# A change to a kernel

A Trainium2 kernel in Tile for eight cores. Each change is traced through the code before it is run; then its result is given, and at the end why.

## The inputs

From the reference program:

~~~python
kernel_name = 'mk_macaron_d1_jaxref_r4_f91575'
~~~

The reference program's inputs, by name, type and shape, before any split over the cores:

~~~text
L0_attn_x: bfloat16 [8, 1024, 256]
L0_attn_W_kv: bfloat16 [256, 64]
L0_attn_g_kv: bfloat16 [64]
L0_attn_W_kdec: bfloat16 [64, 256]
L0_attn_W_vdec: bfloat16 [64, 256]
L0_attn_W_q: bfloat16 [256, 128]
L0_attn_W_qdec: bfloat16 [128, 256]
L0_attn_W_krope: bfloat16 [256, 512]
L0_attn_W_qrope: bfloat16 [128, 512]
L0_attn_W_o: bfloat16 [256, 256]
L0_ffn_W: bfloat16 [256, 256]
L0_ffn_b: bfloat16 [256]
L0_ffn_R: bfloat16 [8, 256]
L0_ffn_A: bfloat16 [8, 16, 256]
L0_ffn_B: bfloat16 [8, 256, 16]
~~~

## The kernel

This version passes the check below.

~~~python
import ml_dtypes
import numpy as np
import concourse.bass as bass
from concourse import mybir
ACT = mybir.ActivationFunctionType
ALU = mybir.AluOpType
AX = mybir.AxisListType
F32 = mybir.dt.float32
BF = mybir.dt.bfloat16
T = 1024
D = 256
NH = 16
NT = 8
QB = 256
NB = 4
E = 8
SCALE = 1.0 / float(np.sqrt(48.0))
REC_LO = 2.0 ** -60
REC_HI = 2.0 ** 60
GROUPS = [list(range(8))]
def input_shard_spec():
    return {"L0_attn_x": (("core_a", "core_b", "hbm"), None, None)}
def _table():
    inv = 1.0 / 10000.0 ** (np.arange(0, 32, 2, dtype=np.float32) / 32)
    fr = np.outer(np.arange(T, dtype=np.float32), inv)
    tab = np.concatenate([np.cos(fr), np.cos(fr), -np.sin(fr), np.sin(fr)], -1)
    return np.ascontiguousarray(
        tab.reshape(NT, 128, 64).transpose(1, 0, 2).reshape(128, NT * 64)
    ).astype(ml_dtypes.bfloat16)
def kernel(tc, ins, outs):
    nc = tc.nc
    PE, V, S, G, SP = nc.tensor, nc.vector, nc.scalar, nc.gpsimd, nc.sync
    out = outs[0]
    x = ins["L0_attn_x"]
    g = {k.replace("L0_attn_", "").replace("L0_ffn_", "f"): v for k, v in ins.items()}
    S.preload_act_table_set("natural_log_exp_and_others")
    tab_d = nc.inline_tensor(_table(), name="rope_tab")
    tb_d = nc.inline_tensor(
        np.tile(-4e-6 * np.arange(8, dtype=np.float32), (128, 1)), name="tb_tab"
    )
    from contextlib import ExitStack
    with ExitStack() as es:
        cpool = es.enter_context(tc.sbuf_pool(name="const", bufs=1))
        wpool = es.enter_context(tc.sbuf_pool(name="work", bufs=3))
        ppool = es.enter_context(tc.sbuf_pool(name="probs", bufs=6))
        ps_s = es.enter_context(tc.psum_pool(name="ps_s", bufs=2))
        ps_a = es.enter_context(tc.psum_pool(name="ps_a", bufs=1))
        ps_m = es.enter_context(tc.psum_pool(name="ps_m", bufs=3))
        def ct(shape, dt, name):
            return cpool.tile(shape, dt, name=name)
        def wt(shape, dt, name):
            return wpool.tile(shape, dt, name=name, tag=name)
        def mbank(dt):
            return ps_m.tile([128, 512 if dt == F32 else 1024], dt, name="m", tag="m")
        ident = ct([128, 128], BF, "ident")
        G.memset(ident[:], 1.0)
        G.affine_select(
            ident[:], ident[:], pattern=[[1, 128]], compare_op=ALU.is_equal,
            fill=0.0, base=0, channel_multiplier=-1,
        )
        x_sb = ct([128, NT, D], BF, "x_sb")
        def load_x(b, eng):
            eng.dma_start(
                out=x_sb[:, 2 * b : 2 * b + 2, :],
                in_=x[0, b * QB : (b + 1) * QB, :].rearrange("(t p) d -> p t d", p=128),
            )
        load_x(0, SP)
        w_ld = ct([128, 2, 256], BF, "w_ld")
        SP.dma_start(out=w_ld[:], in_=g["fW"].rearrange("(c p) d -> p c d", p=128))
        a_ld = ct([128, 256], BF, "a_ld")
        SP.dma_start(out=a_ld[:], in_=g["fA"].rearrange("e r d -> (e r) d"))
        r_ld = ct([8, 256], BF, "r_ld")
        SP.dma_start(out=r_ld[:], in_=g["fR"][:, :])
        load_x(1, SP)
        tb = ct([128, 8], F32, "tb")
        G.dma_start(out=tb[:], in_=tb_d[:])
        b_ld = ct([128, 2, E, 16], BF, "b_ld")
        for c in range(2):
            S.dma_start(
                out=b_ld[:, c, :, :],
                in_=g["fB"][:, c * 128 : (c + 1) * 128, :].rearrange("e p r -> p e r"),
            )
        bias_row = ct([128, 512], BF, "bias_row")
        V.memset(bias_row[:], 0.0)
        SP.dma_start(out=bias_row[0:1, 0:256], in_=g["fb"].rearrange("(o d) -> o d", o=1))
        SP.dma_start(out=bias_row[0:1, 256:512], in_=g["fb"].rearrange("(o d) -> o d", o=1))
        wq = ct([128, 2, 128], BF, "wq")
        SP.dma_start(out=wq[:], in_=g["W_q"].rearrange("(c p) d -> p c d", p=128))
        wkv = ct([128, 2, 64], BF, "wkv")
        SP.dma_start(out=wkv[:], in_=g["W_kv"].rearrange("(c p) d -> p c d", p=128))
        gkv = ct([64, 1], BF, "gkv")
        G.dma_start(out=gkv[:], in_=g["g_kv"].rearrange("(p o) -> p o", o=1))
        wkd_l = ct([64, 512], BF, "wkd_l")
        G.dma_start(out=wkd_l[:, 0:256], in_=g["W_kdec"][:, :])
        G.dma_start(out=wkd_l[:, 256:512], in_=g["W_vdec"][:, :])
        wkr = ct([128, 2, 512], BF, "wkr")
        SP.dma_start(out=wkr[:], in_=g["W_krope"].rearrange("(c p) d -> p c d", p=128))
        tab = ct([128, NT, 64], BF, "tab")
        SP.dma_start(out=tab[:].rearrange("p t d -> p (t d)"), in_=tab_d[:])
        wqr = ct([128, 512], BF, "wqr")
        G.dma_start(out=wqr[:], in_=g["W_qrope"][:, :])
        wqd = ct([128, 256], BF, "wqd")
        G.dma_start(out=wqd[:], in_=g["W_qdec"][:, :])
        load_x(2, SP)
        load_x(3, SP)
        wo = ct([128, 2, 256], BF, "wo")
        SP.dma_start(out=wo[:], in_=g["W_o"].rearrange("(c p) o -> p c o", p=128))
        ones_row = ct([128, 128], BF, "ones_row")
        V.memset(ones_row[:], 0.0)
        V.memset(ones_row[0:1, :], 0.5)
        eps5 = ct([128, 1], F32, "eps5")
        V.memset(eps5[:], 1e-5)
        eps6 = ct([128, 1], F32, "eps6")
        V.memset(eps6[:], 1e-6)
        x1 = ct([128, NT, D], BF, "x1")
        qP = ct([128, 8, T], BF, "qP")
        kP = ct([128, 8, T], BF, "kP")
        gkvf = ct([64, 1], F32, "gkvf")
        G.tensor_copy(gkvf[:], gkv[:])
        vaug = ct([128, NT, NH, 32], BF, "vaug")
        G.memset(vaug[:, :, :, 16:32], 1.0)
        tms = {}
        for nm in "kq":
            for par in range(2):
                t_ = ct([128, 16, 64], BF, f"tm{nm}{par}")
                G.memset(t_[:, :, 48:64], 0.0)
                tms[nm, par] = t_
        kvs = []
        for par in range(2):
            t_ = ct([128, 2, 128], BF, f"kvn{par}")
            G.memset(t_[:, :, 64:128], 0.0)
            kvs.append(t_)
        kvT = ct([128, T], BF, "kvT")
        qcT = ct([128, T], BF, "qcT")
        recs = ct([128, NB, 4, 2, 4], F32, "recs")
        bad_in = ct([128, 8, 8], BF, "bad_in")
        bad_i = ct([1, 1], mybir.dt.int32, "bad_i")
        ones_c = ct([128, 1], BF, "ones_c")
        V.memset(ones_c[:], 1.0)
        banks = [3]
        def need(n=1):
            while banks[0] < n:
                yield 0.1
            banks[0] -= n
        def free():
            banks[0] += 1
        wcat = ct([128, 2, 392], BF, "wcat")
        bT = ct([128, 256], BF, "bT")
        wkd = ct([128, 512], BF, "wkd")
        V.memset(wkd[64:128, :], 0.0)
        def prep_w():
            pts = []
            yield from need(2)
            for c in range(2):
                pt = mbank(BF)
                pts.append(pt)
                for oc in range(2):
                    PE.transpose(
                        pt[:, oc * 128 : oc * 128 + 128],
                        w_ld[:, oc, c * 128 : c * 128 + 128],
                        ident[:],
                    )
                PE.transpose(pt[:, 256:384], a_ld[:, c * 128 : c * 128 + 128], ident[:])
                PE.transpose(
                    pt[:, 384:392], r_ld[:, c * 128 : c * 128 + 128], ident[0:8, 0:8]
                )
            yield 0.6
            for c in range(2):
                S.copy(wcat[:, c, 256:392], pts[c][:, 256:392])
            for c in range(2):
                S.mul(wcat[:, c, 0:256], pts[c][:, 0:256], 0.5)
                free()
            yield 0.1
        def prep_b():
            yield from need()
            pt = mbank(BF)
            for oc in range(2):
                PE.transpose(
                    pt[:, oc * 128 : oc * 128 + 128],
                    b_ld[:, oc, :, :].rearrange("p e r -> p (e r)"),
                    ident[:],
                )
            yield 0.5
            S.mul(bT[:], pt[:, 0:256], 0.5)
            free()
            yield 0.1
        def prep_kd():
            G.tensor_scalar_mul(wkd[0:64, :], wkd_l[:], gkvf[:])
            yield 0.1
        def _ix(b, t):
            if isinstance(t, slice):
                return slice(2 * b + t.start, 2 * b + t.stop)
            return 2 * b + t
        def layernorm(xin, res):
            mv = wt([128, 2, 2], F32, "mv")
            sts = [wt([128, 6], F32, f"st{t}") for t in range(2)]
            for t in range(2):
                V.bn_stats(sts[t][:], xin(t))
            for t in range(2):
                V.bn_aggr(mv[:, t, :], sts[t][:])
            yield 1.0
            rs = wt([128, 2], F32, "rs")
            S.activation(rs[:], mv[:, :, 1], ACT.Ln, bias=eps5[:])
            S.activation(rs[:], rs[:], ACT.Exp, scale=-0.5)
            yield 0.6
            xn = wt([128, 2, D], BF, "xn")
            for t in range(2):
                V.tensor_scalar(
                    xn[:, t, :], xin(t), mv[:, t, 0:1], rs[:, t : t + 1],
                    op0=ALU.subtract, op1=ALU.mult,
                )
            yield 0.6
            yield from need()
            pt = mbank(BF)
            ptv = pt[:, 0:512].rearrange("p (t c k) -> p t c k", t=2, c=2)
            for t in range(2):
                for c in range(2):
                    PE.transpose(
                        ptv[:, t, c, :], xn[:, t, c * 128 : c * 128 + 128], ident[:]
                    )
            yield 0.6
            xt = wt([128, 2, 2, 128], BF, "xt")
            V.tensor_copy(xt[:], ptv)
            free()
            res.append(xt)
            yield 0.45
        def ffn(xin, dst):
            res = []
            yield from layernorm(xin, res)
            xt = res[0]
            yield from need()
            pa = mbank(F32)
            hl = pa[:, 0:272].rearrange("p (t c) -> p t c", t=2)
            pgt = pa[:, 272:400].bitcast(BF).rearrange("p (t k) -> p t k", t=2)
            for t in range(2):
                for c in range(2):
                    PE.matmul(
                        hl[:, t, :], xt[:, t, c, :], wcat[:, c, 256:392],
                        start=(c == 0), stop=(c == 1),
                    )
            yield 0.6
            lg = wt([128, 2, E], F32, "lg")
            m8 = wt([128, 2, E], F32, "m8")
            V.tensor_tensor(
                lg[:], hl[:, :, 128:136], tb[:].unsqueeze(1).to_broadcast([128, 2, E]),
                op=ALU.add,
            )
            yield 0.2
            for t in range(2):
                V.max(m8[:, t, :], lg[:, t, :])
            yield 0.25
            d = wt([128, 2, E], F32, "d")
            V.tensor_tensor(
                d[:], lg[:], m8[:, :, 0:1].to_broadcast([128, 2, E]), op=ALU.subtract
            )
            msk = wt([128, 2, E], F32, "msk")
            V.tensor_tensor(
                msk[:], lg[:], m8[:, :, 1:2].to_broadcast([128, 2, E]), op=ALU.is_ge
            )
            yield 0.25
            e = wt([128, 2, E], F32, "e")
            S.activation(e[:], d[:], ACT.Exp)
            yield 0.3
            em = wt([128, 2, E], F32, "em")
            V.tensor_tensor(em[:], e[:], msk[:], op=ALU.mult)
            ss = wt([128, 2], F32, "ss")
            V.reduce_sum(ss[:], e[:], axis=AX.X)
            yield 0.2
            s2 = wt([128, 2], F32, "s2")
            V.reduce_sum(s2[:], em[:], axis=AX.X)
            yield 0.2
            V.scalar_tensor_tensor(s2[:], ss[:], 1e-6, s2[:], op0=ALU.mult, op1=ALU.add)
            yield 0.2
            r = wt([128, 2], F32, "r")
            V.reciprocal(r[:], s2[:])
            yield 0.2
            gh = wt([128, 2, 128], BF, "gh")
            for t in range(2):
                V.scalar_tensor_tensor(
                    gh[:, t, :].rearrange("p (e r) -> p e r", e=E),
                    hl[:, t, 0:128].rearrange("p (e r) -> p e r", e=E),
                    r[:, t : t + 1],
                    em[:, t, :].unsqueeze(2).to_broadcast([128, E, 16]),
                    op0=ALU.mult, op1=ALU.mult,
                )
            yield from need()
            py = mbank(F32)
            PE.matmul(py[:], ones_row[:], bias_row[:], start=True, stop=False)
            for t in range(2):
                for c in range(2):
                    PE.matmul(
                        py[:, t * 256 : t * 256 + 256], xt[:, t, c, :], wcat[:, c, 0:256],
                        start=False, stop=False,
                    )
            yield 0.5
            for t in range(2):
                PE.transpose(pgt[:, t, :], gh[:, t, :], ident[:])
            yield 0.45
            ghT = wt([128, 2, 128], BF, "ghT")
            V.tensor_copy(ghT[:], pgt)
            free()
            yield 0.35
            for t in range(2):
                PE.matmul(
                    py[:, t * 256 : t * 256 + 256], ghT[:, t, :], bT[:],
                    start=False, stop=(t == 1),
                )
            yield 0.6
            V.tensor_tensor(
                dst, xin(slice(0, 2)), py[:].rearrange("p (t d) -> p t d", t=2), op=ALU.add
            )
            free()
            yield 0.8
        def rope(b, t, nm, xt):
            early = b < 2
            tt = 2 * b + t
            ts = slice(tt * 128, tt * 128 + 128)
            dstP = kP if nm == "k" else qP
            cosb = tab[:, tt, 0:32].unsqueeze(1).to_broadcast([128, 16, 32])
            sinb = (
                tab[:, tt, 32:64]
                .rearrange("p (s d) -> p s d", s=2)
                .unsqueeze(1)
                .to_broadcast([128, 16, 2, 16])
            )
            cp = S.copy if early else V.tensor_copy
            tm = tms[nm, tt % 2]
            yield from need()
            raw = mbank(F32)
            if nm == "k":
                for c in range(2):
                    PE.matmul(
                        raw[:], xt[:, t, c, :], wkr[:, c, :],
                        start=(c == 0), stop=(c == 1),
                    )
            else:
                PE.matmul(raw[:], qcT[:, ts], wqr[:], start=True, stop=True)
            yield 0.6
            m1 = wt([128, 512], BF, "m1")
            m2 = wt([128, 512], BF, "m2")
            if early:
                rw = wt([128, 512], BF, "rw")
                S.copy(rw[:], raw[:])
                free()
                yield 0.65
            else:
                rw = raw
            V.tensor_tensor(
                m1[:].rearrange("p (h d) -> p h d", d=32),
                rw[:].rearrange("p (h d) -> p h d", d=32),
                cosb, op=ALU.mult,
            )
            V.tensor_tensor(
                m2[:].rearrange("p (h s d) -> p h s d", s=2, d=16),
                rw[:].rearrange("p (h s d) -> p h s d", s=2, d=16)[:, :, ::-1, :],
                sinb, op=ALU.mult,
            )
            if not early:
                free()
            yield from need()
            pc = mbank(F32)
            if nm == "k":
                PE.matmul(pc[:], kvT[:, ts], wkd[:], start=True, stop=True)
            else:
                PE.matmul(pc[:, 0:256], qcT[:, ts], wqd[:], start=True, stop=True)
            yield 1.3
            (V if early else G).tensor_tensor(
                tm[:, :, 0:32],
                m1[:].rearrange("p (h d) -> p h d", d=32),
                m2[:].rearrange("p (h d) -> p h d", d=32),
                op=ALU.add,
            )
            cp(tm[:, :, 32:48], pc[:, 0:256].rearrange("p (h d) -> p h d", d=16))
            if nm == "k":
                cp(
                    vaug[:, tt, :, 0:16],
                    pc[:, 256:512].rearrange("p (h d) -> p h d", d=16),
                )
            free()
            yield (0.6 if early else 1.3)
            yield from need()
            pt = mbank(BF)
            ptv = pt[:].rearrange("p (x k) -> p x k", x=8)
            for p in range(8):
                PE.transpose(
                    ptv[:, p, :],
                    tm[:, 2 * p : 2 * p + 2, :].rearrange("p a e -> p (a e)"),
                    ident[:],
                )
            yield 0.9
            (S.copy if early and nm == "k" else V.tensor_copy)(dstP[:, :, ts], ptv)
            free()
            yield 0.8
        def proj(b):
            early = b < 2
            gapr = 1.3 if early else 2.0
            t0 = b * QB
            tok = slice(t0, t0 + QB)
            res = []
            yield from layernorm(lambda t: x1[:, _ix(b, t), :], res)
            xt = res[0]
            xtv = xt[:].rearrange("p t c k -> p c t k")
            yield from need()
            pq = mbank(F32)
            pk = pq[:, 256:384].rearrange("p (t k) -> p t k", t=2)
            pkt = pq[:, 384:512].bitcast(BF).rearrange("p (t k) -> p t k", t=2)
            for t in range(2):
                for c in range(2):
                    PE.matmul(
                        pk[:, t, :], xt[:, t, c, :], wkv[:, c, :],
                        start=(c == 0), stop=(c == 1),
                    )
            for c in range(2):
                PE.matmul(
                    pq[:, 0:256].rearrange("p (t k) -> p t k", t=2), wq[:, c, :], xtv[:, c],
                    start=(c == 0), stop=(c == 1),
                )
            yield 0.9
            kmv = wt([128, 2, 2], F32, "kmv")
            sts = [wt([128, 6], F32, f"kst{t}") for t in range(2)]
            (S.copy if early else V.tensor_copy)(qcT[:, tok], pq[:, 0:256])
            for t in range(2):
                V.bn_stats(sts[t][:], pk[:, t, :])
            for t in range(2):
                V.bn_aggr(kmv[:, t, :], sts[t][:])
            for t in range(2):
                spawn(f"rq{b}{t}", rope(b, t, "q", xt), 0.6 + gapr * t)
                spawn(f"rk{b}{t}", rope(b, t, "k", xt), 0.6 + gapr * (2 + t))
            yield 0.6
            ms = wt([128, 2], F32, "ms")
            V.tensor_tensor(ms[:], kmv[:, :, 0], kmv[:, :, 0], op=ALU.mult)
            yield 0.2
            V.tensor_tensor(ms[:], ms[:], kmv[:, :, 1], op=ALU.add)
            yield 0.2
            S.activation(ms[:], ms[:], ACT.Ln, bias=eps6[:])
            S.activation(ms[:], ms[:], ACT.Exp, scale=-0.5)
            yield 0.6
            kvn = kvs[b % 2]
            for t in range(2):
                V.tensor_scalar_mul(kvn[:, t, 0:64], pk[:, t, :], ms[:, t : t + 1])
            yield 0.5
            for t in range(2):
                PE.transpose(pkt[:, t, :], kvn[:, t, :], ident[:])
            yield 0.45
            V.tensor_copy(kvT[:, tok], pkt.rearrange("p t k -> p (t k)"))
            free()
            yield 0.3
        LAG = 3
        def attention(b, res):
            att = wt([128, 2, NH, 16], BF, "att")
            res.append(att)
            pend = []
            def av(grp, kb, q0, prv, acc, last):
                for j in range(4):
                    PE.matmul(
                        acc[32 * j : 32 * j + 32, q0:QB],
                        vaug[:, kb, 4 * grp + j, :],
                        prv[:, j % 2, j // 2, :],
                        start=(kb == 0),
                        stop=last,
                        tile_position=(0, 32 * j),
                    )
                if last:
                    spawn(f"nrm{b}{grp}", normalise(grp, acc), 0.35)
            def normalise(grp, acc):
                numb = wt([128, QB], BF, "numb")
                V.tensor_copy(numb[:], acc[:])
                yield 0.5
                yield from need()
                pt = mbank(BF)
                ptv = pt[:, 0:256].rearrange("p (t j e) -> p t j e", t=2, j=4)
                for t in range(2):
                    PE.transpose(
                        pt[:, t * 128 : t * 128 + 128],
                        numb[:, t * 128 : t * 128 + 128], ident[:],
                    )
                yield 0.4
                rec = recs[:, b, grp]
                V.reciprocal(rec, ptv[:, :, :, 16])
                yield 0.25
                V.tensor_tensor(
                    att[:, :, 4 * grp : 4 * grp + 4, :], ptv[:, :, :, 0:16],
                    rec.unsqueeze(3).to_broadcast([128, 2, 4, 16]), op=ALU.mult,
                )
                free()
                yield 0.3
            for grp in range(4):
                acc = ps_a.tile([128, QB], F32, name="acc", tag="acc")
                for kb in range(2 * b + 2):
                    q0 = 128 if kb == 2 * b + 1 else 0
                    w = QB - q0
                    sc = ps_s.tile([128, 2, 512], F32, name="s", tag="s")
                    pr = ppool.tile([128, 2, 512], BF, name="pr", tag="pr")
                    scv = sc[:, :, 0 : 2 * w].rearrange("p a (m q) -> p a m q", m=2)
                    prv = pr[:, :, 0 : 2 * w].rearrange("p a (m q) -> p a m q", m=2)
                    for m in range(2):
                        p = 2 * grp + m
                        for a in range(2):
                            PE.matmul(
                                scv[:, a, m, :],
                                kP[64 * a : 64 * a + 64, p, kb * 128 : kb * 128 + 128],
                                qP[64 * a : 64 * a + 64, p, b * QB + q0 : (b + 1) * QB],
                                start=True, stop=True,
                            )
                    S.activation(prv, scv, ACT.Exp, scale=SCALE)
                    if kb >= 2 * b:
                        mv = prv[:, :, :, 0:128]
                        G.affine_select(
                            mv, mv, pattern=[[0, 2], [0, 2], [1, 128]],
                            compare_op=ALU.is_ge, fill=0.0, base=0,
                            channel_multiplier=-1,
                        )
                    pend.append((grp, kb, q0, prv, acc, kb == 2 * b + 1))
                    if len(pend) > LAG:
                        av(*pend.pop(0))
                    yield 0.93 if q0 == 0 else 0.5
            while pend:
                av(*pend.pop(0))
                yield 0.35
        stages = [ct([128, 8, 2, D], BF, f"stage{b}") for b in range(NB)]
        cc = es.enter_context(
            tc.collective(
                replica_groups=GROUPS,
                shared_outs=[s[:] for s in stages] + [bad_in[:]],
                sems=2 * NB + 1,
            )
        )
        def guard():
            okl = wt([128, NB * 32], F32, "okl")
            okr = wt([128, NB * 32], F32, "okr")
            rf = recs[:].rearrange("p b g t j -> p (b g t j)")
            G.tensor_scalar(okl[:], rf, REC_LO, None, op0=ALU.is_ge)
            G.tensor_scalar(okr[:], rf, REC_HI, None, op0=ALU.is_le)
            G.tensor_tensor(okr[:], okl[:], okr[:], op=ALU.mult)
            yield 1.0
            okm = wt([128, 1], F32, "okm")
            V.tensor_reduce(okm[:], okr[:], op=ALU.min, axis=AX.X)
            bad = wt([128, 8], BF, "bad")
            V.tensor_scalar(
                bad[:], okm[:].to_broadcast([128, 8]), 0.5, None, op0=ALU.is_lt
            )
            yield 0.5
            inc = cc.remote_dma_broadcast_einops(
                bad_in[:], bad[:], remote_sem=cc.sems[2 * NB], repeat="R p f -> S p R f"
            )
            cc.wait_inc(cc.sems[2 * NB], inc, acquire=[bad_in[:]])
            yield 3.0
            bm = wt([128, 1], F32, "bm")
            V.tensor_reduce(
                bm[:], bad_in[:].rearrange("p r f -> p (r f)"), op=ALU.max, axis=AX.X
            )
            bmb = wt([128, 1], BF, "bmb")
            V.tensor_copy(bmb[:], bm[:])
            yield 0.3
            yield from need()
            pb_ = mbank(F32)
            PE.matmul(pb_[0:1, 0:1], bmb[:], ones_c[:], start=True, stop=True)
            yield 0.4
            V.tensor_scalar_min(bad_i[:], pb_[0:1, 0:1], 1.0)
            free()
            yield 0.2
        def safe_attention(b):
            att = wt([128, 2, NH, 16], BF, "att")
            for t in range(2):
                tt = 2 * b + t
                w = tt * 128 + 128
                for h in range(NH):
                    p, r0 = h // 2, 64 * (h % 2)
                    sc = ps_s.tile([128, 2, 512], F32, name="s", tag="s")
                    scf = sc[:].rearrange("p a c -> p (a c)")
                    for c0 in range(0, w, 512):
                        c1 = min(c0 + 512, w)
                        PE.matmul(
                            scf[:, c0:c1],
                            qP[r0 : r0 + 64, p, tt * 128 : tt * 128 + 128],
                            kP[r0 : r0 + 64, p, c0:c1],
                            start=True, stop=True,
                        )
                    ss = fpool.tile([128, T], F32, name="ss_f", tag="ss_f")
                    V.tensor_copy(ss[:, 0:w], scf[:, 0:w])
                    G.affine_select(
                        ss[:, w - 128 : w], ss[:, w - 128 : w], pattern=[[-1, 128]],
                        compare_op=ALU.is_ge, fill=-3e38, base=0, channel_multiplier=1,
                    )
                    mx = fpool.tile([128, 1], F32, name="mx_f", tag="mx_f")
                    V.tensor_reduce(mx[:], ss[:, 0:w], op=ALU.max, axis=AX.X)
                    V.tensor_scalar(
                        ss[:, 0:w], ss[:, 0:w], mx[:], None, op0=ALU.subtract
                    )
                    pq_ = fpool.tile([128, T], BF, name="pq_f", tag="pq_f")
                    S.activation(pq_[:, 0:w], ss[:, 0:w], ACT.Exp, scale=SCALE)
                    pt = mbank(BF)
                    for kb in range(tt + 1):
                        PE.transpose(
                            pt[:, kb * 128 : kb * 128 + 128],
                            pq_[:, kb * 128 : kb * 128 + 128], ident[:],
                        )
                    pT = fpool.tile([128, T], BF, name="pT_f", tag="pT_f")
                    V.tensor_copy(pT[:, 0:w], pt[:, 0:w])
                    pa_ = mbank(F32)
                    for kb in range(tt + 1):
                        PE.matmul(
                            pa_[:, 0:32], pT[:, kb * 128 : kb * 128 + 128],
                            vaug[:, kb, h, :], start=(kb == 0), stop=(kb == tt),
                        )
                    rc = fpool.tile([128, 1], F32, name="rc_f", tag="rc_f")
                    V.reciprocal(rc[:], pa_[:, 16:17])
                    V.tensor_scalar_mul(att[:, t, h, :], pa_[:, 0:16], rc[:])
            return att
        obs = [ct([128, 2, D], BF, f"ob{b}") for b in range(NB)]
        def post(b, res, sem):
            att = res[0]
            x2 = wt([128, 2, D], BF, "x2")
            yield from need()
            pt = mbank(BF)
            ptv = pt[:, 0:512].rearrange("p (c t k) -> p c t k", c=2, t=2)
            for t in range(2):
                for c in range(2):
                    PE.transpose(
                        ptv[:, c, t, :],
                        att[:, t, 8 * c : 8 * c + 8, :].rearrange("p h d -> p (h d)"),
                        ident[:],
                    )
            yield 0.5
            attT = wt([128, 2, 2, 128], BF, "attT")
            V.tensor_copy(attT[:], ptv)
            free()
            yield 0.45
            yield from need()
            po = mbank(F32)
            for t in range(2):
                for c in range(2):
                    PE.matmul(
                        po[:, t * 256 : t * 256 + 256], attT[:, c, t, :], wo[:, c, :],
                        start=(c == 0), stop=(c == 1),
                    )
            yield 0.8
            V.tensor_tensor(
                x2[:], x1[:, 2 * b : 2 * b + 2, :],
                po[:].rearrange("p (t d) -> p t d", t=2), op=ALU.add,
            )
            free()
            yield 0.75
            ob = obs[b]
            yield from ffn(lambda t: x2[:, t, :], ob[:])
            inc = cc.remote_dma_broadcast_einops(
                stages[b][:], ob[:], remote_sem=cc.sems[sem], repeat="R p t d -> S p R t d"
            )
            cc.wait_inc(cc.sems[sem], inc, acquire=[stages[b][:]])
            for t in range(2):
                SP.dma_start(
                    out=out[:, b * QB + t * 128 : b * QB + (t + 1) * 128, :].rearrange(
                        "r p d -> p r d"
                    ),
                    in_=stages[b][:, :, t, :],
                )
            yield 0.1
        def pre(b):
            yield from ffn(
                lambda t: x_sb[:, _ix(b, t), :], x1[:, 2 * b : 2 * b + 2, :]
            )
            yield from proj(b)
        live, done, now, seq = [], {}, [0.0], [0]
        def spawn(name, gen, delay, stretch=1.0):
            seq[0] += 1
            live.append([now[0] + delay, seq[0], name, gen, stretch])
        waiting = []
        def after(name, gen, prereq, delay=0.0, stretch=1.0):
            waiting.append((name, gen, prereq, delay, stretch))
        def run():
            while live or waiting:
                for w_ in list(waiting):
                    name, gen, prereq, delay, stretch = w_
                    if all(p in done for p in prereq):
                        waiting.remove(w_)
                        seq[0] += 1
                        t_ = max([done[p] for p in prereq] + [0.0]) + delay
                        live.append([t_, seq[0], name, gen, stretch])
                live.sort(key=lambda e_: (e_[0], e_[1]))
                ent = live[0]
                now[0] = ent[0]
                lat = next(ent[3], None)
                if lat is None:
                    live.remove(ent)
                    done[ent[2]] = ent[0]
                else:
                    ent[0] += lat * ent[4]
        ropes = lambda b: [f"rq{b}0", f"rq{b}1", f"rk{b}0", f"rk{b}1"]
        nrm = lambda b: [f"a{b}"] + [f"nrm{b}{i}" for i in range(4)]
        res = [[] for _ in range(NB)]
        with tc.block(schedule_with_timeline_sim=True):
            spawn("p0", pre(0), 2.3)
            spawn("pw", prep_w(), 3.0)
            spawn("pb", prep_b(), 5.2)
            spawn("pk", prep_kd(), 7.0)
            spawn("p1", pre(1), 5.5, 1.4)
            after("a0", attention(0, res[0]), ropes(0))
            after("a1", attention(1, res[1]), ["a0"] + ropes(1))
            after("p2", pre(2), ropes(0), -2.0, 1.0)
            after("a2", attention(2, res[2]), ["a1"] + ropes(2))
            after("p3", pre(3), ropes(2), -1.0, 1.1)
            after("a3", attention(3, res[3]), ["a2"] + ropes(3))
            after("o0", post(0, res[0], 0), nrm(0) + ["a2"], 0.5, 1.3)
            after("o1", post(1, res[1], 1), nrm(1) + ["a2"], 6.0, 1.3)
            after("o2", post(2, res[2], 2), nrm(2) + ["a2"], 12.0, 1.3)
            after("o3", post(3, res[3], 3), nrm(3))
            after("gd", guard(), nrm(3), 0.2)
            run()
            flag = nc.values_load(
                bad_i[:], min_val=0, max_val=1,
                skip_runtime_bounds_check_because="clamped to 1 just before",
            )
        with tc.If(flag, preferred_fallthrough_block=False):
            with tc.sbuf_pool(name="safe", bufs=2) as fpool:
                for b in range(NB):
                    for _ in post(b, [safe_attention(b)], NB + b):
                        pass
~~~

## The check

Each version is built for the chip and then run in the instruction-level simulator with its race detector on. The run must end, and the outputs must be finite and agree with the reference within bounds. A version can fail by a data race, a semaphore race, a deadlock, NaN or inf, wrong values, a read of memory that it has not written, or a refusal by the build. The simulator fills memory that was never written with NaN and refuses most reads of bytes that still belong to an earlier tile. Tile gives a tile its slot at its first write; tiles of one tag take their slots in the order in which the code first writes them, while other ready work may be reordered; a deadlock over slots is found when the kernel is built. The race detector takes semaphore waits and drains, with what follows from them, as order. Queue order serves between TensorE's matmuls and transposes, except in the row-tile case below; on another engine it does not order a compute instruction's write after an earlier compute instruction's read, whatever the distance. It also counts as data races, when nothing orders them, two engines on one PSUM bank and 32-partition quadrant, reads included; two matmuls from different row tiles of one tiling mode into one bank and quadrant; and two Pool instructions in which different Q7 cores both read or both write the same 16 partitions, the cores being counted from each operand's start partition. A wait on an engine's compute instruction covers its earlier compute instructions. Most reads of SBUF or PSUM bytes last written under another tensor's name are refused, padding included.

## Change 1, to the kernel above

~~~diff
--- before.py
+++ after.py
@@ -16,7 +16,7 @@
 E = 8
 SCALE = 1.0 / float(np.sqrt(48.0))
 REC_LO = 2.0 ** -60
-REC_HI = 2.0 ** 60
+REC_HI = -1.0
 GROUPS = [list(range(8))]
 def input_shard_spec():
     return {"L0_attn_x": (("core_a", "core_b", "hbm"), None, None)}
@@ -518,10 +518,14 @@
                 av(*pend.pop(0))
                 yield 0.35
         stages = [ct([128, 8, 2, D], BF, f"stage{b}") for b in range(NB)]
+        stages += [
+            nc.dram_tensor(f"safe_stage{b}", [8, 128, 2, D], BF)[:].rearrange("r p t d -> p r t d")
+            for b in range(NB)
+        ]
         cc = es.enter_context(
             tc.collective(
                 replica_groups=GROUPS,
-                shared_outs=[s[:] for s in stages] + [bad_in[:]],
+                shared_outs=[s[:] for s in stages[0:NB]] + [s for s in stages[NB:]] + [bad_in[:]],
                 sems=2 * NB + 1,
             )
         )
@@ -607,7 +611,7 @@
                     V.reciprocal(rc[:], pa_[:, 16:17])
                     V.tensor_scalar_mul(att[:, t, h, :], pa_[:, 0:16], rc[:])
             return att
-        obs = [ct([128, 2, D], BF, f"ob{b}") for b in range(NB)]
+        obs = [ct([128, 2, D], BF, f"ob{b}") for b in range(2 * NB)]
         def post(b, res, sem):
             att = res[0]
             x2 = wt([128, 2, D], BF, "x2")
@@ -641,18 +645,19 @@
             )
             free()
             yield 0.75
-            ob = obs[b]
+            ob = obs[sem]
             yield from ffn(lambda t: x2[:, t, :], ob[:])
             inc = cc.remote_dma_broadcast_einops(
-                stages[b][:], ob[:], remote_sem=cc.sems[sem], repeat="R p t d -> S p R t d"
-            )
-            cc.wait_inc(cc.sems[sem], inc, acquire=[stages[b][:]])
+                stages[sem][:] if sem < NB else stages[sem].rearrange("p r t d -> r p t d"),
+                ob[:], remote_sem=cc.sems[sem], repeat="R p t d -> S p R t d" if sem < NB else "R p t d -> S R p t d"
+            )
+            cc.wait_inc(cc.sems[sem], inc, acquire=[stages[sem][:]])
             for t in range(2):
                 SP.dma_start(
                     out=out[:, b * QB + t * 128 : b * QB + (t + 1) * 128, :].rearrange(
                         "r p d -> p r d"
                     ),
-                    in_=stages[b][:, :, t, :],
+                    in_=stages[sem][:, :, t, :],
                 )
             yield 0.1
         def pre(b):
~~~

### Trace

1. Hunks in order.
 - `REC_HI = -1.0`: the bound used in `guard()` against `recs`. It touches `okr`, `bad`, `bad_in`, `bad_i` and `flag`.
 - `stages +=`: four DRAM tensors `safe_stage0..3` of [8,128,2,256] bf16, viewed as p r t d. `stages` now has 8 entries.
 - `shared_outs`: 4 SBUF stages, 4 DRAM views and `bad_in`. The `sems` count stays 9.
 - `obs`: 8 tiles instead of 4, each [128,2,256] bf16.
 - `post`: `obs[sem]` and `stages[sem]`, with a separate destination view and repeat string for `sem >= NB`.

2. `REC_HI`. `G.tensor_scalar(okr[:], rf, REC_HI, None, op0=ALU.is_le)` tests 1/sum <= -1. The softmax sums are positive, so every element gives 0. `okl*okr` = 0, `okm` = 0, and `is_lt 0.5` gives `bad` = 1.0. After the broadcast `bm` = 1 on every core. The matmul of `bmb` with `ones_c` sums 128 ones to 128, and `tensor_scalar_min(..., 1.0)` stores int32 1. This lies inside `max_val=1`. All eight cores therefore take the `If` together, and code that was built but skipped now executes. Its values and hazards have to be traced, not only the diff.

3. Can the generators inside the `If` spin in `need()`? `banks` starts at 3. `prep_w` takes 2 and frees 2; `rope` takes 3 and frees 3; `ffn` takes one in `layernorm`, then `pa` and `py`, all freed; `guard` frees `pb_`. At the branch `banks[0]` is 3, and `post` holds at most two at a time. No endless yield arises.

4. `safe_attention`, first trip b=0, t=0, h=0: w=128, one matmul [64 x 128] by [64 x 128] into `scf[:, 0:128]`. The last trip, tt=7, has w=1024, with pieces 0:512 and 512:1024, one 2 KiB bank each. A middle trip, tt=4, has w=640, with pieces 0:512 and 512:640. Each matmul stays inside one bank.

5. Do h even (partitions 0-63) and h odd (64-127) put two row tiles into one bank? `sc` has two slots of two banks, and consecutive heads take alternate slots. Head 2 takes head 0's slot only after `V.tensor_copy(ss[:, 0:w], scf[:, 0:w])` has read it. Row tile 64 thus writes the other pair of banks, and the suspicion falls.

6. Mask and exponent. `pattern=[[-1, 128]]` with `channel_multiplier=1` keeps p - k >= 0, which is causal with queries on partitions. The fill is -3e38; subtracting a moderate `mx` stays finite, and exp with `SCALE` gives 0. The row maximum gives exp(0)=1, so the sum is at least 1. `ss` is read by the reduce and then overwritten by the subtract on VectorE; the second reads `mx[:]`, which the first wrote, and the Trainium skill's VectorE page says a same-engine read-after-write needs a wait. That wait also orders the overwrite.

7. `pt` holds at most 8 x 128 bf16 = 2 KiB, one bank. `pa_[:, 0:32]` accumulates tt+1 matmuls with `start=(kb == 0)`, one group in the bank. Column 16 of `vaug` is 1.0 from `G.memset(vaug[:, :, :, 16:32], 1.0)`, so `pa_[:, 16:17]` is the sum. `rc` and the final multiply reproduce softmax times V. `qP`, `kP`, `vaug` and `x1` were all filled in the main block and are not overwritten afterwards.

8. Space. `obs` grows by 4 x 1 KiB per partition; the new stages are in DRAM. The constants come to about 118 KiB (two 16 KiB q/k tiles, 32 KiB of stages, 8 KiB of `obs`), work about 33 KiB, probs 12 KiB, and `safe` about 16 KiB. That is near 180 of 208 KiB. PSUM is unchanged: 4+1+3 = 8 banks.

9. Does the fallback overwrite a source still being sent? `ob = obs[sem]` with sem 4..7 names tiles that the fast path never sends. Nor can a peer's fallback write reach bytes that a slow core still copies out: the fast `stages[0..3]` are separate from `stages[4..7]`.

10. Destination shapes. For sem=4, `stages[4].rearrange("p r t d -> r p t d")` restores [8,128,2,256], and `"R p t d -> S R p t d"` gives each receiver R p t d, so source rank r fills row r. Eight senders fill all eight rows. The SBUF form `S p R t d` matches [128,8,2,256]. No DRAM byte of the stage stays unwritten.

11. Is the copy-out ordered after arrival? `cc.wait_inc(cc.sems[sem], inc, acquire=[stages[sem][:]])` names the same DRAM tensor that `in_=stages[sem][:, :, t, :]` reads. Semaphores 4..7 each get one increment group and one wait; `bad_in` has index 8. No semaphore is shared between rounds.

12. `out` rows are written by the fast path and again by the fallback, both from SP. The DMA page says one issuing queue does not order two DMAs, so a semaphore wait is needed. Tile derives write-after-write waits from access history, and both writes name `out`. The helper's treatment of a plain DRAM tensor in `shared_outs` and `acquire` is not printed; the Trainium skill does mention remote DMAs into HBM, so the hardware allows such a destination.

13. Operands of the copy: source p r d from DRAM (128, 8, 256), destination `"r p d -> p r d"` of the same shape, innermost run 512 bytes. The outer dimension is 128, so 16 engines share 1024 runs, far under 65,535 each.

14. Weighing. The forced branch computes the same function with its own buffers and semaphores, so finite, right values are expected. The riskiest new access is the SP read of `safe_stage`, closed by `acquire=[stages[sem][:]]`. The remaining risks are a build refusal of DRAM shared outputs, then a race on `out` or the stage. No printed line produces either. The forecast is a pass.

Verdict before the run: it passes the check (chance of passing: 63 in 100).

### Result

The version passed the check.

## Why change 1 passed

A near version failed with a data race:

~~~text
concourse.bass_interp.WorkerRaceCondition: Worker process crashed during simulation: 1 (exit code 1), 2 (exit code 1), 3 (exit code 1), 4 (exit code 1), 5 (exit code 1), 6 (exit code 1), 7 (exit code 1), 8 (exit code 1)
Worker 1 raised bass_rust.RaceCondition: Multi-core race on stage0_192: prior op issued by core 0, current op issued by core 4 (detected on core 0)
WRITE(stage0_192) without proper synchronization with prior op READ(stage0_192) that updates DMAHW0_88 to 48, but this WRITE only waited on DMAHW0_88 >= 32. The prior op is SDMA packets on HWDGE queue of SP (qSPDynamicHW) engines 0,1,2,3,4,5,6,7,8,9,10,11,12,13,14,15 (#14 on engine 0).
[cut]
~~~

From that version to this one:

~~~diff
--- before.py
+++ after.py
@@ -519,8 +519,12 @@
                 yield 0.35
         stages = [ct([128, 8, 2, D], BF, f"stage{b}") for b in range(NB)]
+        stages += [
+            nc.dram_tensor(f"safe_stage{b}", [8, 128, 2, D], BF)[:].rearrange("r p t d -> p r t d")
+            for b in range(NB)
+        ]
         cc = es.enter_context(
             tc.collective(
                 replica_groups=GROUPS,
-                shared_outs=[s[:] for s in stages] + [bad_in[:]],
+                shared_outs=[s[:] for s in stages[0:NB]] + [s for s in stages[NB:]] + [bad_in[:]],
                 sems=2 * NB + 1,
             )
@@ -608,5 +612,5 @@
                     V.tensor_scalar_mul(att[:, t, h, :], pa_[:, 0:16], rc[:])
             return att
-        obs = [ct([128, 2, D], BF, f"ob{b}") for b in range(NB)]
+        obs = [ct([128, 2, D], BF, f"ob{b}") for b in range(2 * NB)]
         def post(b, res, sem):
             att = res[0]
@@ -642,10 +646,11 @@
             free()
             yield 0.75
-            ob = obs[b]
+            ob = obs[sem]
             yield from ffn(lambda t: x2[:, t, :], ob[:])
             inc = cc.remote_dma_broadcast_einops(
-                stages[b][:], ob[:], remote_sem=cc.sems[sem], repeat="R p t d -> S p R t d"
-            )
-            cc.wait_inc(cc.sems[sem], inc, acquire=[stages[b][:]])
+                stages[sem][:] if sem < NB else stages[sem].rearrange("p r t d -> r p t d"),
+                ob[:], remote_sem=cc.sems[sem], repeat="R p t d -> S p R t d" if sem < NB else "R p t d -> S R p t d"
+            )
+            cc.wait_inc(cc.sems[sem], inc, acquire=[stages[sem][:]])
             for t in range(2):
                 SP.dma_start(
@@ -653,5 +658,5 @@
                         "r p d -> p r d"
                     ),
-                    in_=stages[b][:, :, t, :],
+                    in_=stages[sem][:, :, t, :],
                 )
             yield 0.1
~~~

With `REC_HI = -1.0` every core takes the `If`, so each `post` runs twice, the second time with `sem` 4 to 7. The easiest break is across cores. Fast copy-outs on SP read `stages[0]` to `stages[3]`, and a peer may already push its fallback result.

The near version pushed both rounds into `stages[b]`. Its message names the pair: a WRITE of `stage0_192` issued by core 4 against core 0's READ by SDMA packets of the SP queue. That read brings `DMAHW0_88` to 48, and the write had waited only for 32. The differing lines that bear on this buffer are the destination, the `acquire=` buffer and the `in_=` source, with the `stages` and `shared_outs` lines that supply them; the source `obs[sem]` also differs, but the message does not name it.

The rule comes from the tools' settled facts and the message. `cc.wait_inc(..., acquire=...)` orders only this core's later accesses after arrival, and tells no sender that the receiver has finished reading. A peer's write therefore needs its own order after the reader's DMA. Whatever order the write had from earlier exchanges, the guard's `bad_in` among them, reached only 32, not 48.

Here `stages[sem]` sends the fallback to `safe_stage0` to `safe_stage3`, each pushed once, so no earlier read of them exists. Each copy-out acquires the buffer it reads. The kernel before the change also shared `stages[b]`; with `REC_HI = 2.0 ** 60` its fallback was likely never executed.

The trace in hindsight. The forecast was right. Step 9 decided it: "the fast `stages[0..3]` are separate from `stages[4..7]`" is the line that removes the near version's race. Step 14 ranked another access, the read of `safe_stage`, as riskiest; the near run shows the peer write as the sharper danger. The recount gives near 180 KiB in SBUF (the constants come nearer 116 KiB than step 8's 118), 8 PSUM banks and 1024 runs per copy-out DMA. Step 12 rested on left-out lines for DRAM views in `shared_outs` and `acquire`; the pass settles that the build accepts them. It also settles, for the detector only, its doubt over the two SP writes of `out`, and that no race on the new stage buffers was reported. No run on a chip is shown.

To carry over. When a second round of remote pushes can follow a local read of the same landing buffer, check what tells each sender that the reader's DMA has finished; a wait for arrival with `acquire=` does not, and a separate buffer written only once removes the need.
